# A change to a kernel

A Trainium2 kernel in raw Bass. Each change is traced through the code before it is run; then its result is given, and at the end why.

## The inputs

From the reference program:

~~~python
kernel_name = 'mk_recurrent_d1_jaxref_r8_4167d1'
~~~

The reference program's inputs, by name, type and shape:

~~~text
L0_attn_x: float32 [2, 1024, 128]
L0_attn_W_qkv: float32 [4, 128, 3072]
L0_attn_W_r: float32 [4, 128, 1024]
L0_attn_W_o: float32 [4, 1024, 128]
L0_attn_u: float32 [16, 64]
L0_attn_v: float32 [16, 64]
L0_attn_ln1_g: float32 [4, 128]
L0_attn_ln1_b: float32 [4, 128]
L0_attn_W_ff1: float32 [4, 128, 512]
L0_attn_b_ff1: float32 [4, 512]
L0_attn_W_ff2: float32 [4, 512, 128]
L0_attn_b_ff2: float32 [4, 128]
L0_attn_ln2_g: float32 [4, 128]
L0_attn_ln2_b: float32 [4, 128]
L0_ffn_w_router: float32 [8, 128]
L0_ffn_w_up: float32 [8, 512, 128]
L0_ffn_b_up: float32 [8, 512]
L0_ffn_w_down: float32 [8, 128, 512]
L0_ffn_b_down: float32 [8, 128]
~~~

## The kernel

This version passes the check below. Parts that the changes do not touch are left out, as marked.

~~~python
from contextlib import ExitStack
import concourse.bass as bass
from concourse import mybir
LAYERS, BATCH, SEQ, D, HEADS, DH, FF = 4, 2, 1024, 128, 16, 64, 512
EXPERTS, UP = 8, 512
PAIRS = HEADS // 2
# ... lines 7 to 16 stand in the diff
    f32r = mybir.dt.float32r
    ALU = mybir.AluOpType
    ACT = mybir.ActivationFunctionType
    AX = mybir.AxisListType.X
    SCALE = DH ** -0.5
    EPS = 1e-5
    ctx = ExitStack()
    with ctx:
        def sb(name, shape, dt=f32):
            return ctx.enter_context(nc.sbuf_tensor(name, shape, dt))
        def sem(name):
            return ctx.enter_context(nc.semaphore(name))
# ... lines 29 to 32 left out
        c_dram = nc.dram_tensor("c_scratch", [HEADS, 2, SEQ], f32).ap()
        rowsum_dram = nc.dram_tensor("rowsum_scratch", [PAIRS, 2, SEQ], f32).ap()
# ... lines 35 to 40 left out
        hT = sb("hT", [D, SEQ])
        h_hi = sb("h_hi", [D, SEQ], f32r)
        h_lo = sb("h_lo", [D, SEQ], f32r)
        big = sb("big", [128, 8 * SEQ])
# ... lines 45 to 50 left out
        q1 = sb("q1", [128, 2, 2, SEQ], f32r)
        q2 = sb("q2", [128, 2, 2, SEQ], f32r)
        k1 = sb("k1", [128, 2, 2, SEQ], f32r)
        k2 = sb("k2", [128, 2, 2, SEQ], f32r)
        qm = sb("qm", [128, 2, SEQ], f32r)
        kq_hi = sb("kq_hi", [128, 2, SEQ], f32r)
        kq_lo = sb("kq_lo", [128, 2, SEQ], f32r)
        v_slot = sb("v_slot", [128, 2, KT, 128])
# ... lines 59 to 65 stand in the diff
        rc_hi = sb("rc_hi", [128, 128], f32r)
        rc_lo = sb("rc_lo", [128, 128], f32r)
        rrow = sb("rrow", [2 * HEADS, SEQ], f32r)
# ... lines 69 to 71 left out
        rs_l = sb("rs_l", [128, 4])
# ... lines 73 to 80 stand in the diff
        lg = sb("lg", [128, 16, EXPERTS])
        w_rt = sb("w_rt", [D, EXPERTS])
        tie = sb("tie", [128, EXPERTS, EXPERTS])
        rt1 = sb("rt1", [128, 16, EXPERTS])
# ... lines 85 to 91 stand in the diff
        xT = flat_acc[:, 0:SEQ]
        yT = flat_probs[:, 0:SEQ].rearrange("p (t n) -> p t n", n=128)
        xn = big[:, 0:TOK]
        gacc = big[:, TOK:2 * TOK]
        gate_b = [big[:, TOK * (2 + i):TOK * (3 + i)] for i in range(2)]
# ... lines 97 to 104 left out
        bank = [ctx.enter_context(nc.psum_tensor(f"bank{i}", [128, HALF], f32)) for i in range(4)]
        mxp = ctx.enter_context(nc.psum_tensor("mxp", [128, 2, HALF], f32))
        pv = ctx.enter_context(nc.psum_tensor("pv", [128, HALF], f32))
        pj = ctx.enter_context(nc.psum_tensor("pj", [128, HALF], f32))
        acc_bank = [pv, pj]
        consts = sem("consts_loaded")
        ready0 = sem("constants_ready")
        seeded = sem("semaphores_seeded")
        x_in = sem("x_loaded")
        ln_t, ln_var, ln_rs, ln_y, ln_b, ln_out = (sem(s) for s in (
            "ln_transposed", "ln_variance", "ln_rstd", "ln_normalised", "ln_back", "ln_out"))
        dve_chain, act_chain = sem("dve_chain"), sem("act_chain")
        xn_out = sem("xn_stored")
        lg_done, route_ln, route_ex, route_g, route_tr, route_cp, route_out = (sem(s) for s in (
            "logits", "route_sub", "route_exp", "route_gates", "route_transposed", "route_copied", "route_stored"))
        e_in = [sem("expert_loaded0"), sem("expert_loaded1")]
# ... lines 121 to 135 stand in the diff
        add_done = [sem("sum_added0"), sem("sum_added1")]
        pv_ev, sum_mm, sum_cp, sum_out = sem("pv_evacuated"), sem("sum_mm"), sem("sum_copied"), sem("sums_stored")
        rc_in, rc_chain, rc_done, rrow_in = sem("sums_loaded"), sem("rc_chain"), sem("rc_done"), sem("rc_rows")
# ... lines 139 to 146 stand in the diff
        @block.sync
        def _(sp):
            for s, k in SEEDS:
                sp.sem_inc(s, k)
            sp.sem_inc(seeded, 1)
# ... lines 152 to 155 left out
            sp.dma_start(st_rT, a["rT"]).then_inc(consts, 16)
# ... lines 157 to 166 left out
            with sp.Fori(0, EXPERTS // 2) as ep:
                for s in range(2):
# ... lines 169 to 173 left out
                    sp.dma_start(gate_b[s], route_dram[bass.ds(e, 1), :].broadcast_to([128, TOK])).then_inc(e_in[s], 16)
# ... lines 175 to 179 left out
            def load_w(m, l, p):
                sp.wait_ge(w_split, m + 1)
                sp.wait_ge(seeded, 1)
                sp.dma_start(w_raw[:, 0:2, :], a["W_qkv"][l, :, 0:2 * SEQ].rearrange(
                    "d (t a n) -> d t a n", t=2, n=128)[:, :, p, :]).then_inc(wraw_in, 16)
# ... lines 185 to 208 stand in the diff
            def m_rows(m, s, half):
                sp.wait_ge(m_split, 2 * m + half + 1)
                for h in range(2):
# ... lines 212 to 266 stand in the diff
                    sp.dma_start(raw(rrow[0:HEADS, :]), raw(rc_hi[:, :])).then_inc(rrow_in, 16)
                    sp.dma_start(raw(rrow[HEADS:2 * HEADS, :]), raw(rc_lo[:, :])).then_inc(rrow_in, 16)
                sp.wait_ge(ln_out, 4 * b * LAYERS + 4 * LAYERS + 4)
                sp.dma_start(st_wv, a["xT"].rearrange("d (b n) -> d b n", b=BATCH)[:, b, :]).then_inc(fin_in, 16)
                sp.dma_start(st_wk, g_dram[b]).then_inc(fin_in, 16)
                sp.wait_ge(fin_done, 2 * b + 4)
                sp.dma_start(out_t.rearrange("d (b n) -> d b n", b=BATCH)[:, b, :], st_t0).then_inc(res_out, 16)
            sp.wait_ge(res_out, BATCH * 16 + 16)
        @block.tensor
        def _(pe):
            def ln(H, half):
                for i in range(4):
                    t = half * 4 + i
                    last = nc.tensor.transpose(mxp[:, half, i * 128:(i + 1) * 128], xT[:, t * 128:(t + 1) * 128], ident[:, :])
                last.then_inc(ln_t, 1)
            def ln_back(H, half):
                pe.wait_ge(ln_y, H + 1)
                for i in range(4):
                    last = nc.tensor.transpose(mxp[:, half, i * 128:(i + 1) * 128], yT[:, half * 4 + i, :], ident[:, :])
# ... lines 286 to 302 left out
            for t in range(16):
                last = nc.tensor.transpose(bank[t // 4][0:EXPERTS, (t % 4) * 128:(t % 4 + 1) * 128], lg[:, t, :], ident[:, :])
# ... lines 305 to 307 left out
            with pe.Fori(0, EXPERTS // 2) as ep:
                for s in range(2):
# ... lines 310 to 315 left out
                    def down(tc):
                        pe.wait_ge(mo_acc, e * 4 + tc + 7)
                        pe.wait_ge(gelu_done, (e * 4 + tc) * 4 + 8)
                        for f in range(4):
                            last = nc.tensor.matmul(acc_bank[tc % 2][:, :], e_dn[s][:, f, :], e_h[tc % 2][:, f, :],
                                                    start=(f == 0), stop=(f == 3))
                        last.then_inc(down_done, 1)
                    pe.wait_ge(e_in[s], ep * 64 + 64)
                    up(0)
                    for tc in range(4):
# ... lines 326 to 334 stand in the diff
                ops = [(w_hi, w, h_hi), (w_hi, w, h_lo), (w_lo, w, h_hi)]
                if kind == "k":
                    ops += [(w_hi, 2, r_hi), (w_hi, 2, r_lo), (w_lo, 2, r_hi)]
                for j, (wt, k, x) in enumerate(ops):
                    last = nc.tensor.matmul(pj[:, :], wt[:, k, :], x[:, cols], start=(j == 0), stop=(j == len(ops) - 1))
# ... lines 340 to 358 stand in the diff
                                 start=False, stop=True).then_inc(st_done, 1)
            def sums(n, half):
                for h in range(2):
# ... lines 362 to 387 stand in the diff
                        pe.wait_ge(pv_ev, 2 * n + half + 1)
                    if step == 0:
# ... lines 390 to 424 stand in the diff
                            pe.wait_ge(v_ev, 16 * g + i - 3)
                        b_i = (i + 2) % 4
                        if i in (2, 3):
# ... lines 428 to 434 stand in the diff
                        max_tile(n0, 0, t)
                        t += 1
# ... lines 437 to 450 stand in the diff
                        if i < 2 * PAIRS:
                            if i >= 4:
                                pe.wait_ge(vec_norm, 2 * PAIRS * g + i - 3)
                            nc.tensor.matmul(bank[i % 4][:, :], sel[:, i // 2, :], rrow[:, (i % 2) * HALF:(i % 2 + 1) * HALF],
                                             start=True, stop=True).then_inc(bc_mm, 1)
                        if i >= 3:
                            o = i - 3
                            pe.wait_ge(vec_norm, 2 * PAIRS * g + o + 1)
                            last = nc.tensor.matmul(acc_bank[o % 2][:, :], w_o[:, o // 2, :],
                                                    vecT[:, o // 2, (o % 2) * HALF:(o % 2 + 1) * HALF],
# ... lines 461 to 467 left out
                    for half in range(2):
                        ln_back(H + half, half)
                        pe.wait_ge(ln_out, H + half + 1)
                        hs = slice(half * HALF, (half + 1) * HALF)
# ... lines 472 to 488 left out
        def _(act):
# ... lines 490 to 510 left out
            with act.Fori(0, EXPERTS // 2) as ep:
                for s in range(2):
                    e = ep * 2 + s
                    act.wait_ge(e_in[s], ep * 64 + 64)
                    for tc in range(4):
                        act.wait_ge(down_done, e * 4 + tc + 1)
                        for f in range(4):
                            act.wait_ge(up_done, (e * 4 + tc) * 4 + f + 1)
                            nc.scalar.activation(e_h[tc % 2][:, f, :], bank[f][:, :], ACT.Gelu,
                                                 bias=bias_e[:, s, f:f + 1]).then_inc(gelu_done, 1)
            act.wait_ge(mo_acc, 4 * EXPERTS + 8)
# ... lines 522 to 550 stand in the diff
                    act.wait_ge(sum_out, 32 * n + 1)
                nc.scalar.activation(srow[:, half * HALF:(half + 1) * HALF], pj[:, :], ACT.Copy).then_inc(sum_cp, 1)
            with act.Fori(0, BATCH) as b:
                with act.Fori(0, LAYERS) as l:
                    g = b * LAYERS + l
# ... lines 556 to 570 stand in the diff
                        if i >= 4 and c == 0:
                            act.wait_ge(v_out[t % 2], 64 * g + 16 * (t // 2))
                        nc.scalar.activation((st_t0, st_t1)[t % 2][:, c * HALF:(c + 1) * HALF], bank[(i + 2) % 4][:, :],
                                             ACT.Copy).then_inc(v_ev, 1)
# ... lines 575 to 585 stand in the diff
                        ln(H + half, half, None)
                    for half in range(2):
                        hs = slice(half * HALF, (half + 1) * HALF)
                        ln_finish(H + half, half, hT[:, hs], par[:, 0:1], par[:, 1:2])
                        for f in range(4):
                            act.wait_ge(f1_mm, 8 * g + 4 * half + f + 1)
                            nc.scalar.activation(hid[:, f, hs], bank[f][:, :], ACT.Relu, bias=par[:, 5 + f:6 + f])\
                                .then_inc(f1_act, 1)
                    for half in range(2):
                        hs = slice(half * HALF, (half + 1) * HALF)
# ... lines 596 to 599 left out
                    for half in range(2):
                        hs = slice(half * HALF, (half + 1) * HALF)
                        ln_finish(H + 2 + half, half, hT[:, hs], par[:, 2:3], par[:, 3:4])
        @block.vector
        def _(dve):
# ... lines 605 to 667 left out
            with dve.Fori(0, EXPERTS // 2) as ep:
                for s in range(2):
                    e = ep * 2 + s
                    dve.wait_ge(e_in[s], ep * 64 + 64)
                    for tc in range(4):
# ... lines 673 to 675 left out
                        nc.vector.scalar_tensor_tensor(e_tmp, acc_bank[tc % 2][:, :], bias_e[:, s, 4:5], gate_b[s][:, ts],
                                                       op0=ALU.add, op1=ALU.mult).then_inc(wc_chain, 1)
                        dve.wait_ge(wc_chain, e * 4 + tc + RC + 1)
                        nc.vector.tensor_tensor(gacc[:, ts], gacc[:, ts], e_tmp, ALU.add).then_inc(mo_acc, 1)
            dve.wait_ge(sig, 1)
            nc.vector.tensor_tensor(gacc, gacc, gate_b[0], ALU.mult).then_inc(gfin, 1)
            WC0 = RC + 4 * EXPERTS
            def lo_half(m, i):
                kq, c = i // 2, i % 2
                cs = slice(c * HALF, (c + 1) * HALF)
                dve.wait_ge(hi_done, 4 * m + i + 1)
# ... lines 687 to 715 stand in the diff
                        nc.vector.tensor_copy(ac, pr).then_inc(add_done[0], 1)
# ... lines 717 to 752 stand in the diff
                    nc.vector.tensor_copy(rc_hi[:, :], rc[:, :]).then_inc(rc_chain, 1)
                    dve.wait_ge(rc_chain, 2 * g + 2)
                    nc.vector.tensor_tensor(rc_lo[:, :], rc[:, :], rc_hi[:, :].bitcast(f32), ALU.subtract).then_inc(rc_done, 1)
                    dve.wait_ge(pv_ev, 2 * (n0 + PAIRS) + 1)
                    for i in range(2 * PAIRS):
                        v = vecT[:, i // 2, (i % 2) * HALF:(i % 2 + 1) * HALF]
                        dve.wait_ge(bc_mm, 2 * PAIRS * g + i + 1)
# ... lines 760 to 766 stand in the diff
                            ln(4 * g + 4 + 2 * k + half, half, None)
                dve.wait_ge(ln_out, 4 * b * LAYERS + 4 * LAYERS + 4)
                dve.wait_ge(fin_in, b * 32 + 32)
                nc.vector.tensor_tensor(st_t0, hT[:, :], st_wk, ALU.mult).then_inc(fin_done, 1)
                dve.wait_ge(fin_done, 2 * b + 3)
                nc.vector.tensor_tensor(st_t0, st_t0, st_wv, ALU.add).then_inc(fin_done, 1)
        @block.gpsimd
        def _(pool):
            pool.wait_ge(seeded, 1)
            pool.wait_ge(ready0, 3)
            def split_w(m):
                pool.wait_ge(wraw_in, 32 * m + 32)
                pool.wait_ge(proj, 4 * m + 1)
                nc.gpsimd.tensor_tensor(w_hi[:, :, :], w_raw[:, :, :], zeros[:, 0:384].rearrange("p (a n) -> p a n", a=3),
                                        ALU.add).then_inc(split_chain, 1)
# ... lines 782 to 792 stand in the diff
                        nc.gpsimd.tensor_tensor(ac, pr, zeros[:, :], ALU.add).then_inc(add_done[1], 1)
                    else:
                        pool.wait_ge(add_done[1], 16 * n + step + 2)
                        nc.gpsimd.tensor_tensor(ac, ac, pr, ALU.add).then_inc(add_done[1], 1)
                    if split2 and step == SPLIT_AT:
                        split_w(n + 2)
            with pool.Fori(0, BATCH) as b:
                with pool.Fori(0, LAYERS) as l:
# ... lines 801 to 811 stand in the diff
    ang = pos[:, None] * freq[None, :].astype(np.float32)
    return np.ascontiguousarray(np.concatenate([np.sin(ang), np.cos(ang)], axis=-1).T.astype(np.float32))
def kernel(**inputs):
# ... lines 815 to 820 left out
    sel = np.zeros((2 * HEADS, PAIRS, 128), np.float32)
# ... lines 822 to 851 left out
~~~

## The check

Each version is built for the chip and then run in the instruction-level simulator with its race detector on. The run must end, and the outputs must be finite and agree with the reference within bounds. A version can fail by a data race, a semaphore race, a deadlock, NaN or inf, wrong values, a read of memory that it has not written, or a refusal by the build. The simulator fills memory that was never written with NaN and refuses most reads of bytes that still belong to an earlier tile. The race detector takes semaphore waits and drains, with what follows from them, as order. Queue order serves between TensorE's matmuls and transposes, except in the row-tile case below; on another engine it does not order a compute instruction's write after an earlier compute instruction's read, whatever the distance. It also counts as data races, when nothing orders them, two engines on one PSUM bank and 32-partition quadrant, reads included; two matmuls from different row tiles of one tiling mode into one bank and quadrant; and two Pool instructions in which different Q7 cores both read or both write the same 16 partitions, the cores being counted from each operand's start partition. A wait on an engine's compute instruction covers its earlier compute instructions. Most reads of SBUF or PSUM bytes last written under another tensor's name are refused, padding included.

## Change 1, to the kernel above

~~~diff
--- before.py
+++ after.py
@@ -7,10 +7,13 @@
 KT = SEQ // 128
 HALF = 512
 TOK = BATCH * SEQ
-MX_TILES = 16
+MX_TILES = 32
 PROJ = [("k", 0), ("k", 1), ("q", 0), ("q", 1)]
-MX_AT = [0, 0, 0, 0, 0, 0, 1, 2, 1, 2, 1, 2, 1, 2, 2, 2]
-SPLIT_AT = 6
+PROJ_AT = {6: 0, 7: 1, 11: 2, 13: 3}
+MX_AT = [0, 0, 0, 2, 3, 2, 3, 2, 3, 2, 3, 2, 3, 2, 3, 2]
+SPLIT_AT = 3
+EXP0 = 64
+TAIL_AT = 1
 SUM_AT = 9
 def build(nc, a, out_t):
     f32 = mybir.dt.float32
@@ -59,7 +62,8 @@
         w_raw = sb("w_raw", [D, 3, 128])
         w_hi = sb("w_hi", [D, 3, 128], f32r)
         w_lo = sb("w_lo", [D, 3, 128], f32r)
-        mx = sb("mx", [128, 2, 2, 4])
+        mx = sb("mx", [128, 2, 2, 4, 2])
+        mx_all = sb("mx_all", [128, 2, 2, 4])
         m_hl = sb("m_hl", [128, 2, 2, 2, 4], f32r)
         srow = sb("srow", [128, SEQ])
         rc = sb("rc", [128, 128])
@@ -73,8 +77,7 @@
         rs_y = sb("rs_y", [128, 4])
         rs_t = sb("rs_t", [128, 3, 4])
         rstd = sb("rstd", [128, 4])
-        c_hi = sb("c_hi", [HEADS, SEQ], f32r)
-        c_lo = sb("c_lo", [HEADS, SEQ], f32r)
+        c_hl = sb("c_hl", [HEADS, 2, SEQ], f32r)
         wku = sb("wku", [D, HEADS])
         wrv = sb("wrv", [D, HEADS])
         bias_e = sb("bias_e", [128, 2, 5])
@@ -85,7 +88,7 @@
         rt2 = sb("rt2", [128, 16, EXPERTS])
         rt3 = sb("rt3", [128, 16])
         vecT = big[:, :].rearrange("p (a n) -> p a n", a=PAIRS)
-        st_wv, st_wk, st_wr, st_rT, st_u, st_v, st_t0, st_t1 = (big[:, SEQ * i:SEQ * (i + 1)] for i in range(8))
+        st_wv, st_rT, st_t0, st_t1, st_wk, st_wr, st_u, st_v = (big[:, SEQ * i:SEQ * (i + 1)] for i in range(8))
         hid = big[:, 0:4 * SEQ].rearrange("p (f n) -> p f n", f=4)
         flat_acc = acc[:, :, :, :].rearrange("p a b n -> p (a b n)")
         flat_probs = probs[:, :, :].rearrange("p a n -> p (a n)")
@@ -121,15 +124,15 @@
         up_done, gelu_done, down_done, mo_acc = (sem(s) for s in ("up_done", "gelu_done", "down_done", "expert_added"))
         sig, gfin, g_out = sem("sigmoid_done"), sem("gate_final"), sem("gate_stored")
         h_in = sem("h_loaded")
-        layer_in, weights_in = sem("stage_a_loaded"), sem("layer_weights_loaded")
+        cw_in, layer_in, weights_in = sem("c_weights_loaded"), sem("stage_a_loaded"), sem("layer_weights_loaded")
         hh_done, hl_done = sem("h_hi_done"), sem("h_lo_done")
         wc_done, wc_chain = sem("c_weights_done"), sem("c_weights_chain")
         c_mm, c_hi_done, c_lo_done, c_out = sem("c_mm"), sem("c_hi_done"), sem("c_lo_done"), sem("c_stored")
         v_mm, v_ev, v_out = sem("v_mm"), sem("v_evacuated"), [sem("v_stored0"), sem("v_stored1")]
         wraw_in, w_split, proj = sem("w_raw_loaded"), sem("w_split"), sem("projected")
         hi_done, lo_done = sem("proj_hi_done"), sem("proj_lo_done")
-        dup_k, dup_q, v_in = sem("k_tiles_written"), sem("q_tiles_written"), sem("v_slot_loaded")
-        m_chain, split_chain = sem("m_hi_done"), sem("w_hi_done")
+        max_tiles, score_tiles, v_in = sem("max_tiles_written"), sem("score_tiles_written"), sem("v_slot_loaded")
+        m_chain, split_chain = sem("m_chain"), sem("w_hi_done")
         mx_mm, mx_red, m_split = sem("max_tile"), sem("max_reduced"), sem("max_split")
         m_row = [sem("m_rows0"), sem("m_rows1")]
         st_done, exp_done, pv_done = sem("scores"), sem("exps"), sem("pv_step")
@@ -139,8 +142,9 @@
         bc_mm, vec_norm, op_done, x1_done = sem("rc_broadcast"), sem("vec_normalised"), sem("out_projected"), sem("residual_done")
         f1_mm, f1_act, f2_mm, x2_done = sem("ff1_mm"), sem("ff1_act"), sem("ff2_mm"), sem("ff2_out")
         fin_in, fin_mul, fin_done, res_out = sem("final_loaded"), sem("final_mul"), sem("final_done"), sem("result_stored")
-        SEEDS = [(exp_done, 4), (pv_done, 2), (add_done[0], 2), (add_done[1], 2), (sum_cp, 1), (pv_ev, 1),
-                 (sum_mm, 3), (sum_out, 1), (dup_k, 1), (dup_q, 1), (mx_mm, 1), (mx_red, 1),
+        SEEDS = [(exp_done, EXP0 + 4), (pv_done, 2), (add_done[0], 2), (add_done[1], 2), (sum_cp, 1), (pv_ev, 1),
+                 (sum_mm, 3), (sum_out, 1), (max_tiles, 1), (score_tiles, 1), (mx_mm, 1), (mx_red, 2),
+                 (st_done, 1), (op_done, 1),
                  (proj, 1), (w_split, 1), (m_row[0], 1), (m_row[1], 1),
                  (mo_acc, 8), (gelu_done, 4), (down_done, 2), (fin_done, 2), (res_out, 16)]
         block = ctx.enter_context(nc.Block())
@@ -185,24 +189,21 @@
                 sp.dma_start(w_raw[:, 2, :], a["W_r"][l].rearrange("d (a n) -> d a n", n=128)[:, p, :]).then_inc(wraw_in, 16)
             def raw(x):
                 return x.bitcast(f32)
-            def k_tiles(m, p, s):
-                sp.wait_ge(lo_done, 4 * m + 2)
-                sp.wait_ge(sum_mm, 2 * m + 1)
+            def tiles(m, s, c_rows):
+                sp.wait_ge(lo_done, 4 * m + 4)
+                sp.wait_ge(mx_mm, 32 * m + 1)
                 for h in range(2):
-                    hi, lo = (raw(x[64 * h:64 * h + 64, 0, :]) for x in (kq_hi, kq_lo))
-                    sp.dma_start(raw(k1[0:64, s, h, :]), hi).then_inc(dup_k, 16)
-                    sp.dma_start(raw(k1[64:128, s, h, :]), lo).then_inc(dup_k, 16)
-                    sp.dma_start(raw(k2[0:64, s, h, :]), hi).then_inc(dup_k, 16)
-                    sp.dma_start(raw(k2[64:66, s, h, :]), c_dram[2 * p + h]).then_inc(dup_k, 16)
-            def q_tiles(m, s):
-                sp.wait_ge(lo_done, 4 * m + 4)
-                sp.wait_ge(mx_mm, 16 * m + 1)
+                    hs = slice(64 * h, 64 * h + 64)
+                    sp.dma_start(raw(k2[0:64, s, h, :]), raw(kq_hi[hs, 0, :])).then_inc(max_tiles, 16)
+                    sp.dma_start(raw(qm[0:64, h, :]), raw(kq_hi[hs, 1, :])).then_inc(max_tiles, 16)
+                    c_rows(h)
                 for h in range(2):
-                    hi, lo = (raw(x[64 * h:64 * h + 64, 1, :]) for x in (kq_hi, kq_lo))
-                    sp.dma_start(raw(qm[0:64, h, :]), hi).then_inc(dup_q, 16)
-                    sp.dma_start(raw(q1[0:64, s, h, :]), hi).then_inc(dup_q, 16)
-                    sp.dma_start(raw(q1[64:128, s, h, :]), hi).then_inc(dup_q, 16)
-                    sp.dma_start(raw(q2[0:64, s, h, :]), lo).then_inc(dup_q, 16)
+                    hs = slice(64 * h, 64 * h + 64)
+                    sp.dma_start(raw(k1[0:64, s, h, :]), raw(kq_hi[hs, 0, :])).then_inc(score_tiles, 16)
+                    sp.dma_start(raw(k1[64:128, s, h, :]), raw(kq_lo[hs, 0, :])).then_inc(score_tiles, 16)
+                    sp.dma_start(raw(q1[0:64, s, h, :]), raw(kq_hi[hs, 1, :])).then_inc(score_tiles, 16)
+                    sp.dma_start(raw(q1[64:128, s, h, :]), raw(kq_hi[hs, 1, :])).then_inc(score_tiles, 16)
+                    sp.dma_start(raw(q2[0:64, s, h, :]), raw(kq_lo[hs, 1, :])).then_inc(score_tiles, 16)
             def load_v(g, m, p, s):
                 sp.dma_start(v_slot[:, s, :, :], v_dram.rearrange(
                     "t k (a n) -> k t a n", n=128)[:, :, p, :]).then_inc(v_in, 16)
@@ -212,55 +213,74 @@
                     for i in range(2):
                         sp.dma_start(raw(q2[66 + i:67 + i, s, h, half * HALF:(half + 1) * HALF]),
                                      raw(m_hl[:, half, h, i, :])).then_inc(m_row[half], 16)
-            def unit(g, l, p, s, prep, split2):
+            def store_sums(n, p):
+                sp.wait_ge(sum_cp, 2 * n + 3)
+                sp.wait_ge(seeded, 1)
+                for h in range(2):
+                    sp.dma_start(rowsum_dram.rearrange("a h n -> h a n")[h, p, :], srow[64 * h:64 * h + 1, :]).then_inc(sum_out, 16)
+            def unit(g, l, p, s, prev=True, proj2=True, nxt=True):
                 n = g * PAIRS + p
-                if split2:
+                if proj2:
                     load_w(n + 2, l, p + 2)
-                if prep:
-                    k_tiles(n + 1, p + 1, 1 - s)
-                    q_tiles(n + 1, 1 - s)
+                if nxt:
+                    sp.wait_ge(st_done, 32 * n + 1)
+                    tiles(n + 1, 1 - s, lambda h: sp.dma_start(
+                        raw(k2[64:66, 1 - s, h, :]), c_dram[2 * p + 2 + h]).then_inc(max_tiles, 16))
+                    sp.wait_ge(pv_done, 16 * n + 2)
+                    sp.wait_ge(seeded, 1)
                     load_v(g, n + 1, p + 1, 1 - s)
+                if prev:
+                    store_sums(n - 1, p - 1)
+                if nxt:
                     m_rows(n + 1, 1 - s, 0)
                     m_rows(n + 1, 1 - s, 1)
-                sp.wait_ge(sum_cp, 2 * n + 3)
-                for h in range(2):
-                    sp.dma_start(rowsum_dram.rearrange("a h n -> h a n")[h, p, :], srow[64 * h:64 * h + 1, :]).then_inc(sum_out, 16)
             with sp.Fori(0, BATCH) as b:
                 sp.wait_ge(res_out, 16 * b + 16)
                 sp.wait_ge(fin_done, 2 * b + 2)
                 sp.dma_start(hT[:, :], xn_dram[b]).then_inc(h_in, 16)
                 with sp.Fori(0, LAYERS) as l:
                     g = b * LAYERS + l
+                    load_w(g * PAIRS, l, 0)
+                    sp.wait_ge(op_done, 2 * g + 1)
+                    sp.dma_start(st_wk, a["W_qkv"][l, :, SEQ:2 * SEQ]).then_inc(cw_in, 16)
+                    sp.dma_start(st_u, a["u"].broadcast_to([128, SEQ])).then_inc(cw_in, 16)
+                    sp.dma_start(st_wr, a["W_r"][l]).then_inc(cw_in, 16)
+                    sp.dma_start(st_v, a["v"].broadcast_to([128, SEQ])).then_inc(cw_in, 16)
                     sp.wait_ge(ln_out, 4 * g + 4)
-                    load_w(g * PAIRS, l, 0)
-                    sp.dma_start(st_wk, a["W_qkv"][l, :, SEQ:2 * SEQ]).then_inc(layer_in, 16)
-                    sp.dma_start(st_wr, a["W_r"][l]).then_inc(layer_in, 16)
-                    sp.dma_start(st_u, a["u"].broadcast_to([128, SEQ])).then_inc(layer_in, 16)
-                    sp.dma_start(st_v, a["v"].broadcast_to([128, SEQ])).then_inc(layer_in, 16)
+                    sp.wait_ge(seeded, 1)
                     sp.dma_start(st_rT, a["rT"]).then_inc(layer_in, 16)
                     sp.dma_start(st_wv, a["W_qkv"][l, :, 2 * SEQ:3 * SEQ]).then_inc(layer_in, 16)
+                    load_w(g * PAIRS + 1, l, 1)
                     sp.dma_start(w_o[:, :, :], a["W_o"][l].rearrange("(a p) d -> p a d", p=128)).then_inc(weights_in, 16)
                     sp.dma_start(w_f1[:, :], a["W_ff1"][l]).then_inc(weights_in, 16)
                     sp.dma_start(w_f2[:, :, :], a["W_ff2"][l].rearrange("(c p) d -> p c d", p=128)).then_inc(weights_in, 16)
                     sp.dma_start(par[:, :], a["par"][l]).then_inc(weights_in, 16)
-                    load_w(g * PAIRS + 1, l, 1)
                     sp.wait_ge(c_lo_done, 2 * g + 2)
                     sp.wait_ge(c_hi_done, 2 * g + 2)
-                    sp.dma_start(c_dram[:, 0, :], raw(c_hi[:, :])).then_inc(c_out, 16)
-                    sp.dma_start(c_dram[:, 1, :], raw(c_lo[:, :])).then_inc(c_out, 16)
-                    sp.wait_ge(c_out, 32 * g + 32)
-                    k_tiles(g * PAIRS, 0, 0)
-                    q_tiles(g * PAIRS, 0)
+                    def first_c(h):
+                        sp.dma_start(raw(k2[64:66, 0, h, :]), raw(c_hl[h:h + 1, :, :])).then_inc(max_tiles, 16)
+                    tiles(g * PAIRS, 0, first_c)
+                    sp.dma_start(c_dram[:, 0, :], raw(c_hl[:, 0, :])).then_inc(c_out, 16)
+                    sp.dma_start(c_dram[:, 1, :], raw(c_hl[:, 1, :])).then_inc(c_out, 16)
                     m_rows(g * PAIRS, 0, 0)
                     for i in range(2):
                         sp.wait_ge(v_out[i], 64 * g + 64)
                     load_v(g, g * PAIRS, 0, 0)
                     m_rows(g * PAIRS, 0, 1)
-                    with sp.Fori(0, PAIRS // 2 - 1) as j:
-                        unit(g, l, j * 2, 0, True, True)
-                        unit(g, l, j * 2 + 1, 1, True, True)
-                    unit(g, l, PAIRS - 2, 0, True, False)
-                    unit(g, l, PAIRS - 1, 1, False, False)
+                    sp.wait_ge(c_out, 32 * g + 32)
+                    sp.wait_ge(seeded, 1)
+                    with sp.Fori(0, 1) as p:
+                        unit(g, l, p, 0, prev=False)
+                    with sp.Fori(0, 2) as j:
+                        unit(g, l, j * 2 + 1, 1)
+                        unit(g, l, j * 2 + 2, 0)
+                    with sp.Fori(5, 6) as p:
+                        unit(g, l, p, 1)
+                    with sp.Fori(6, 7) as p:
+                        unit(g, l, p, 0, proj2=False)
+                    with sp.Fori(7, 8) as p:
+                        unit(g, l, p, 1, proj2=False, nxt=False)
+                    store_sums(g * PAIRS + 7, 7)
                     sp.wait_ge(sum_out, 32 * PAIRS * (g + 1) + 1)
                     sp.dma_start(rc[:, :], rowsum_dram.rearrange("a h (c n) -> (a h c) n", n=128)).then_inc(rc_in, 16)
                     sp.wait_ge(rc_done, g + 1)
@@ -326,9 +346,9 @@
                         if tc < 3:
                             up(tc + 1)
                         down(tc)
-            def project(m, i):
+            def project(m, i, after=(1, 2, 3)):
                 kind, c = PROJ[i]
-                if i:
+                if i in after:
                     pe.wait_ge(lo_done, 4 * m + i)
                 cols = slice(c * HALF, (c + 1) * HALF)
                 w = 1 if kind == "k" else 0
@@ -340,19 +360,18 @@
                 last.then_inc(proj, 1)
             def max_tile(m, s, t):
                 if t == 0:
-                    pe.wait_ge(dup_k, 128 * m + 129)
-                    pe.wait_ge(dup_q, 128 * m + 129)
-                half, h, j = t // 8, t // 4 % 2, t % 4
-                pe.wait_ge(mx_red, 16 * m + t + 1)
+                    pe.wait_ge(max_tiles, 96 * m + 97)
+                half, h, j, c = t // 16, t // 8 % 2, t // 2 % 4, t % 2
+                pe.wait_ge(mx_red, 32 * m + t + 1)
                 w = qm[0:66, h, half * HALF:(half + 1) * HALF].rearrange("p (q j) -> p j q", j=4)[:, j, :]
-                for c in range(2):
-                    last = nc.tensor.matmul(mxp[:, c, :], w, k2[0:66, s, h, c * HALF:(c + 1) * HALF], start=True, stop=True)
-                last.then_inc(mx_mm, 1)
+                nc.tensor.matmul(mxp[:, c, :], w, k2[0:66, s, h, c * HALF:(c + 1) * HALF],
+                                 start=True, stop=True).then_inc(mx_mm, 1)
             def scores(n, s, i):
                 half, kt, h = i // 16, i // 2 % 8, i % 2
                 if i % 16 == 0:
                     pe.wait_ge(m_row[half], 64 * n + 65)
-                pe.wait_ge(exp_done, 32 * n + i + 1)
+                    pe.wait_ge(score_tiles, 160 * n + 161)
+                pe.wait_ge(exp_done, EXP0 + 32 * n + i + 1)
                 ks, qs = slice(kt * 128, (kt + 1) * 128), slice(half * HALF, (half + 1) * HALF)
                 nc.tensor.matmul(bank[i % 4][:, :], k1[:, s, h, ks], q1[:, s, h, qs], start=True, stop=False)
                 nc.tensor.matmul(bank[i % 4][:, :], k2[0:68, s, h, ks], q2[0:68, s, h, qs],
@@ -362,26 +381,30 @@
                     pe.wait_ge(add_done[h], 16 * n + 8 * half + 10)
                     last = nc.tensor.matmul(pj[64 * h:64 * h + 64, :], ones[:, :], acc[:, half, h, :], start=True, stop=True)
                 last.then_inc(sum_mm, 1)
-            def unit(g, p, s, prep):
+            def unit(g, p, s, prev=True, proj2=True, nxt=True):
                 n = g * PAIRS + p
                 t = 0
                 for step in range(16):
                     half, kt = step // 8, step % 8
-                    if prep and step == 0:
-                        pe.wait_ge(w_split, n + 3)
-                        pe.wait_ge(sum_cp, 2 * n + 1)
-                    if prep and step < 4:
-                        project(n + 1, step)
-                    if prep and MX_AT[step] > 1:
+                    tiles = MX_AT[step] if nxt else 0
+                    if proj2 and step in PROJ_AT:
+                        i = PROJ_AT[step]
+                        if i == 0:
+                            pe.wait_ge(w_split, n + 4)
+                            pe.wait_ge(sum_cp, 2 * n + 1)
+                        if i == 2:
+                            pe.wait_ge(sum_cp, 2 * n + 2)
+                        project(n + 2, i, after=(1, 3))
+                    if tiles > 0:
                         max_tile(n + 1, 1 - s, t)
                         t += 1
                     if step < 15:
                         scores(n, s, 2 * step + 2)
                         scores(n, s, 2 * step + 3)
-                    elif prep:
+                    elif nxt:
                         scores(n + 1, 1 - s, 0)
                         scores(n + 1, 1 - s, 1)
-                    if prep and MX_AT[step] > 0:
+                    if tiles > 1:
                         max_tile(n + 1, 1 - s, t)
                         t += 1
                     if kt == 0:
@@ -390,35 +413,41 @@
                         pe.wait_ge(v_in, 16 * n + 16)
                     for h in range(2):
                         i = 2 * step + h
-                        pe.wait_ge(exp_done, 32 * n + i + 5)
+                        pe.wait_ge(exp_done, EXP0 + 32 * n + i + 5)
                         last = nc.tensor.matmul(pv[64 * h:64 * h + 64, :], v_slot[:, s, kt, 64 * h:64 * h + 64],
                                                 probs[:, i % 4, :], start=(kt == 0), stop=(kt == 7))
                     last.then_inc(pv_done, 1)
+                    if tiles > 2:
+                        max_tile(n + 1, 1 - s, t)
+                        t += 1
+                    if prev and step == TAIL_AT:
+                        if nxt:
+                            pe.wait_ge(lo_done, 4 * n + 8)
+                        pe.wait_ge(sum_cp, 2 * n)
+                        sums(n - 1, 1)
                     if step == SUM_AT:
-                        if prep:
-                            pe.wait_ge(lo_done, 4 * n + 8)
+                        if proj2:
+                            pe.wait_ge(lo_done, 4 * n + 10)
                         pe.wait_ge(sum_cp, 2 * n + 1)
                         sums(n, 0)
-                pe.wait_ge(sum_cp, 2 * n + 2)
-                sums(n, 1)
             with pe.Fori(0, BATCH) as b:
                 with pe.Fori(0, LAYERS) as l:
                     g = b * LAYERS + l
                     n0 = g * PAIRS
                     pe.wait_ge(ln_out, 4 * g + 4)
-                    pe.wait_ge(hh_done, g + 1)
-                    pe.wait_ge(hl_done, g + 1)
                     pe.wait_ge(w_split, n0 + 2)
                     for i in range(4):
+                        if i < 2:
+                            pe.wait_ge(hh_done, 2 * g + i + 1)
+                            pe.wait_ge(hl_done, 2 * g + i + 1)
                         project(n0, i)
-                        if i == 1:
-                            pe.wait_ge(wc_done, g + 1)
-                            for half in range(2):
-                                hs = slice(half * HALF, (half + 1) * HALF)
-                                nc.tensor.matmul(bank[half][0:HEADS, :], wku[:, :], hT[:, hs], start=True, stop=False)
-                                nc.tensor.matmul(bank[half][0:HEADS, :], wrv[:, :], st_rT[:, hs], start=False, stop=True)\
-                                    .then_inc(c_mm, 1)
-                    pe.wait_ge(layer_in, 96 * g + 96)
+                    pe.wait_ge(layer_in, 32 * g + 32)
+                    pe.wait_ge(wc_done, g + 1)
+                    for half in range(2):
+                        hs = slice(half * HALF, (half + 1) * HALF)
+                        nc.tensor.matmul(bank[half][0:HEADS, :], wku[:, :], hT[:, hs], start=True, stop=False)
+                        nc.tensor.matmul(bank[half][0:HEADS, :], wrv[:, :], st_rT[:, hs], start=False, stop=True)\
+                            .then_inc(c_mm, 1)
                     t = 0
                     for i in range(16):
                         if i >= 4:
@@ -428,7 +457,15 @@
                             pe.wait_ge(c_lo_done, 2 * g + i - 1)
                         nc.tensor.matmul(bank[b_i][:, :], hT[:, (i // 2) * 128:(i // 2 + 1) * 128],
                                          st_wv[:, (i % 2) * HALF:(i % 2 + 1) * HALF], start=True, stop=True).then_inc(v_mm, 1)
-                        if i >= 6:
+                        if i >= 7:
+                            for _ in range(2):
+                                max_tile(n0, 0, t)
+                                t += 1
+                    pe.wait_ge(w_split, n0 + 3)
+                    for i in range(4):
+                        pe.wait_ge(lo_done, 4 * (n0 + 1) + i)
+                        project(n0 + 1, i, after=())
+                        if t < MX_TILES:
                             max_tile(n0, 0, t)
                             t += 1
                     while t < MX_TILES:
@@ -437,14 +474,22 @@
                     pe.wait_ge(v_ev, 16 * g + 16)
                     scores(n0, 0, 0)
                     scores(n0, 0, 1)
-                    with pe.Fori(0, PAIRS // 2 - 1) as j:
-                        unit(g, j * 2, 0, True)
-                        unit(g, j * 2 + 1, 1, True)
-                    unit(g, PAIRS - 2, 0, True)
-                    unit(g, PAIRS - 1, 1, False)
+                    with pe.Fori(0, 1) as p:
+                        unit(g, p, 0, prev=False)
+                    with pe.Fori(0, 2) as j:
+                        unit(g, j * 2 + 1, 1)
+                        unit(g, j * 2 + 2, 0)
+                    with pe.Fori(5, 6) as p:
+                        unit(g, p, 1)
+                    with pe.Fori(6, 7) as p:
+                        unit(g, p, 0, proj2=False)
+                    with pe.Fori(7, 8) as p:
+                        unit(g, p, 1, proj2=False, nxt=False)
+                    pe.wait_ge(sum_cp, 2 * (n0 + 7) + 2)
+                    sums(n0 + 7, 1)
                     pe.wait_ge(rrow_in, 32 * g + 32)
                     pe.wait_ge(weights_in, 64 * g + 64)
-                    pe.wait_ge(exp_done, 32 * (n0 + PAIRS) + 4)
+                    pe.wait_ge(exp_done, EXP0 + 32 * (n0 + PAIRS) + 4)
                     pe.wait_ge(sum_cp, 2 * (n0 + PAIRS) + 1)
                     pe.wait_ge(pv_ev, 2 * (n0 + PAIRS) + 1)
                     for i in range(2 * PAIRS + 3):
@@ -522,29 +567,33 @@
             nc.scalar.activation(gate_b[0], gacc, ACT.Sigmoid).then_inc(sig, 1)
             def hi_half(m, i):
                 kq, c = i // 2, i % 2
-                if i % 2 == 0:
-                    act.wait_ge((dup_k, dup_q)[kq], 128 * m + 1)
+                if i == 0:
+                    act.wait_ge(max_tiles, 96 * m + 1)
+                    act.wait_ge(score_tiles, 160 * m + 1)
                 act.wait_ge(proj, 4 * m + i + 2)
                 nc.scalar.activation(kq_hi[:, kq, c * HALF:(c + 1) * HALF], pj[:, :], ACT.Copy).then_inc(hi_done, 1)
-            def unit(g, p, s, prep):
+            def unit(g, p, prev=True, proj2=True):
                 n = g * PAIRS + p
                 for step in range(16):
-                    half, kt = step // 8, step % 8
                     act.wait_ge(pv_done, 16 * n + step + 1)
                     for h in range(2):
                         act.wait_ge(add_done[h], 16 * n + step + 1)
                         i = 2 * step + h
-                        act.wait_ge(st_done, 32 * n + i + 1)
+                        act.wait_ge(st_done, 32 * n + i + 2)
                         nc.scalar.activation(probs[:, i % 4, :], bank[i % 4][:, :], ACT.Exp, scale=SCALE).then_inc(exp_done, 1)
-                    if prep and step < 4:
-                        hi_half(n + 1, step)
-                    if step == SUM_AT:
+                    if prev and step == 0:
+                        evacuate(n - 1, p - 1, 1)
+                    if step == 8:
+                        evacuate(n, p, 0)
+                    if proj2 and step in PROJ_AT:
+                        hi_half(n + 2, PROJ_AT[step])
+                    if prev and step == TAIL_AT + 1:
+                        sum_copy(n - 1, 1)
+                    if step == SUM_AT + 1:
                         sum_copy(n, 0)
-                    if kt == 7:
-                        act.wait_ge(pv_done, 16 * n + step + 3)
-                        nc.scalar.activation(big[:, bass.ds(p * SEQ + half * HALF, HALF)],
-                                             pv[:, :], ACT.Copy).then_inc(pv_ev, 1)
-                sum_copy(n, 1)
+            def evacuate(n, p, half):
+                act.wait_ge(pv_done, 16 * n + 8 * half + 10)
+                nc.scalar.activation(big[:, bass.ds(p * SEQ + half * HALF, HALF)], pv[:, :], ACT.Copy).then_inc(pv_ev, 1)
             def sum_copy(n, half):
                 act.wait_ge(sum_mm, 2 * n + half + 4)
                 if half == 0:
@@ -556,15 +605,15 @@
                     n0 = g * PAIRS
                     act.wait_ge(h_in, b * 16 + 16)
                     act.wait_ge(ln_out, 4 * g + 4)
-                    nc.scalar.activation(h_hi[:, :], hT[:, :], ACT.Copy).then_inc(hh_done, 1)
-                    for i in range(2):
+                    for half in range(2):
+                        hs = slice(half * HALF, (half + 1) * HALF)
+                        nc.scalar.activation(h_hi[:, hs], hT[:, hs], ACT.Copy).then_inc(hh_done, 1)
+                    for i in range(4):
                         hi_half(n0, i)
                     for half in range(2):
                         act.wait_ge(c_mm, 2 * g + half + 1)
-                        nc.scalar.activation(c_hi[:, half * HALF:(half + 1) * HALF], bank[half][0:HEADS, :], ACT.Copy)\
+                        nc.scalar.activation(c_hl[:, 0, half * HALF:(half + 1) * HALF], bank[half][0:HEADS, :], ACT.Copy)\
                             .then_inc(c_hi_done, 1)
-                    for i in range(2, 4):
-                        hi_half(n0, i)
                     for i in range(16):
                         t, c = i // 2, i % 2
                         act.wait_ge(v_mm, 16 * g + i + 1)
@@ -575,11 +624,20 @@
                         if c:
                             act.wait_ge(v_ev, 16 * g + i + 1)
                             act.dma_start(v_dram[t], (st_t0, st_t1)[t % 2]).then_inc(v_out[t % 2], 16)
-                    with act.Fori(0, PAIRS // 2 - 1) as j:
-                        unit(g, j * 2, 0, True)
-                        unit(g, j * 2 + 1, 1, True)
-                    unit(g, PAIRS - 2, 0, True)
-                    unit(g, PAIRS - 1, 1, False)
+                    for i in range(4):
+                        hi_half(n0 + 1, i)
+                    with act.Fori(0, 1) as p:
+                        unit(g, p, prev=False)
+                    with act.Fori(0, 4) as j:
+                        unit(g, j + 1)
+                    with act.Fori(5, 6) as p:
+                        unit(g, p)
+                    with act.Fori(6, 7) as p:
+                        unit(g, p, proj2=False)
+                    with act.Fori(7, 8) as p:
+                        unit(g, p, proj2=False)
+                    evacuate(n0 + 7, 7, 1)
+                    sum_copy(n0 + 7, 1)
                     H = 4 * g + 4
                     act.wait_ge(weights_in, 64 * g + 64)
                     for half in range(2):
@@ -687,29 +745,30 @@
                 nc.vector.tensor_tensor(kq_lo[:, kq, cs], pj[:, :], kq_hi[:, kq, cs].bitcast(f32), ALU.subtract)\
                     .then_inc(lo_done, 1)
             def max_reduce(m, t):
-                half, h, j = t // 8, t // 4 % 2, t % 4
-                dve.wait_ge(mx_mm, 16 * m + t + 2)
-                nc.vector.reduce_max(mx[:, half, h, j:j + 1], mxp[:, :, :].rearrange("p c n -> p (c n)"), AX).then_inc(mx_red, 1)
-                if t % 8 == 7:
-                    dve.wait_ge(mx_red, 16 * m + t + 2)
+                half, h, j, c = t // 16, t // 8 % 2, t // 2 % 4, t % 2
+                dve.wait_ge(mx_mm, 32 * m + t + 2)
+                nc.vector.reduce_max(mx[:, half, h, j, c:c + 1], mxp[:, c, :], AX).then_inc(mx_red, 1)
+                if t % 16 == 15:
+                    dve.wait_ge(mx_red, 32 * m + t + 3)
+                    nc.vector.tensor_tensor(mx_all[:, half, :, :], mx[:, half, :, :, 0], mx[:, half, :, :, 1],
+                                            ALU.max).then_inc(m_chain, 1)
+                    dve.wait_ge(m_chain, 4 * m + 2 * half + 1)
                     dve.wait_ge(m_row[half], 64 * m + 1)
-                    nc.vector.tensor_scalar(m_hl[:, half, :, 0, :], mx[:, half, :, :], -1.0, None, ALU.mult).then_inc(m_chain, 1)
-                    dve.wait_ge(m_chain, 2 * m + half + 1)
-                    nc.vector.scalar_tensor_tensor(m_hl[:, half, :, 1, :], mx[:, half, :, :], -1.0,
+                    nc.vector.tensor_scalar(m_hl[:, half, :, 0, :], mx_all[:, half, :, :], -1.0, None, ALU.mult).then_inc(m_chain, 1)
+                    dve.wait_ge(m_chain, 4 * m + 2 * half + 2)
+                    nc.vector.scalar_tensor_tensor(m_hl[:, half, :, 1, :], mx_all[:, half, :, :], -1.0,
                                                    m_hl[:, half, :, 0, :].bitcast(f32), op0=ALU.mult,
                                                    op1=ALU.subtract).then_inc(m_split, 1)
-            def unit(g, p, s, prep):
+            def unit(g, p, proj2=True, nxt=True):
                 n = g * PAIRS + p
                 t = 0
                 for step in range(16):
                     half, kt = step // 8, step % 8
-                    if prep and MX_AT[step] > 1:
+                    tiles = MX_AT[step] if nxt else 0
+                    for _ in range(min(tiles, 2)):
                         max_reduce(n + 1, t)
                         t += 1
-                    if prep and MX_AT[step] > 0:
-                        max_reduce(n + 1, t)
-                        t += 1
-                    dve.wait_ge(exp_done, 32 * n + 2 * step + 5)
+                    dve.wait_ge(exp_done, EXP0 + 32 * n + 2 * step + 5)
                     pr, ac = probs[:, 2 * step % 4, :], acc[:, half, 0, :]
                     if kt == 0:
                         dve.wait_ge(sum_mm, 2 * n + half + 2)
@@ -717,36 +776,47 @@
                     else:
                         dve.wait_ge(add_done[0], 16 * n + step + 2)
                         nc.vector.tensor_tensor(ac, ac, pr, ALU.add).then_inc(add_done[0], 1)
-                    if prep and step < 4:
-                        lo_half(n + 1, step)
+                    if proj2 and step in PROJ_AT:
+                        lo_half(n + 2, PROJ_AT[step])
+                    if tiles > 2:
+                        max_reduce(n + 1, t)
+                        t += 1
             with dve.Fori(0, BATCH) as b:
                 with dve.Fori(0, LAYERS) as l:
                     g = b * LAYERS + l
                     n0 = g * PAIRS
-                    dve.wait_ge(hh_done, g + 1)
-                    nc.vector.tensor_tensor(h_lo[:, :], hT[:, :], h_hi[:, :].bitcast(f32), ALU.subtract).then_inc(hl_done, 1)
-                    dve.wait_ge(layer_in, 96 * g + 96)
+                    for half in range(2):
+                        hs = slice(half * HALF, (half + 1) * HALF)
+                        dve.wait_ge(hh_done, 2 * g + half + 1)
+                        nc.vector.tensor_tensor(h_lo[:, hs], hT[:, hs], h_hi[:, hs].bitcast(f32), ALU.subtract).then_inc(hl_done, 1)
+                    lo_half(n0, 0)
+                    dve.wait_ge(cw_in, 64 * g + 64)
                     for i, (w, uv, o) in enumerate(((st_wk, st_u, wku), (st_wr, st_v, wrv))):
-                        nc.vector.tensor_tensor((st_t0, st_t1)[i], w, uv, ALU.mult).then_inc(wc_chain, 1)
+                        nc.vector.tensor_tensor(w, w, uv, ALU.mult).then_inc(wc_chain, 1)
+                        lo_half(n0, i + 1)
                         dve.wait_ge(wc_chain, WC0 + 2 * g + i + 1)
-                        last = nc.vector.tensor_reduce(o[:, :], (st_t0, st_t1)[i].rearrange("p (h d) -> p h d", d=DH), AX, ALU.add)
+                        last = nc.vector.tensor_reduce(o[:, :], w.rearrange("p (h d) -> p h d", d=DH), AX, ALU.add)
                     last.then_inc(wc_done, 1)
-                    for i in range(2):
-                        lo_half(n0, i)
+                    lo_half(n0, 3)
                     for half in range(2):
                         dve.wait_ge(c_hi_done, 2 * g + half + 1)
                         hs = slice(half * HALF, (half + 1) * HALF)
-                        nc.vector.tensor_tensor(c_lo[:, hs], bank[half][0:HEADS, :], c_hi[:, hs].bitcast(f32), ALU.subtract)\
+                        nc.vector.tensor_tensor(c_hl[:, 1, hs], bank[half][0:HEADS, :], c_hl[:, 0, hs].bitcast(f32), ALU.subtract)\
                             .then_inc(c_lo_done, 1)
-                    for i in range(2, 4):
-                        lo_half(n0, i)
-                    for t in range(MX_TILES):
+                    for t in range(18):
                         max_reduce(n0, t)
-                    with dve.Fori(0, PAIRS // 2 - 1) as j:
-                        unit(g, j * 2, 0, True)
-                        unit(g, j * 2 + 1, 1, True)
-                    unit(g, PAIRS - 2, 0, True)
-                    unit(g, PAIRS - 1, 1, False)
+                    for i in range(4):
+                        lo_half(n0 + 1, i)
+                        max_reduce(n0, 18 + i)
+                    for t in range(22, MX_TILES):
+                        max_reduce(n0, t)
+                    with dve.Fori(0, 3) as j:
+                        unit(g, j * 2)
+                        unit(g, j * 2 + 1)
+                    with dve.Fori(6, 7) as p:
+                        unit(g, p, proj2=False)
+                    with dve.Fori(7, 8) as p:
+                        unit(g, p, proj2=False, nxt=False)
                     dve.wait_ge(rc_in, 16 * g + 16)
                     nc.vector.reciprocal(rc[:, :], rc[:, :]).then_inc(rc_chain, 1)
                     dve.wait_ge(rc_chain, 2 * g + 1)
@@ -760,7 +830,7 @@
                         nc.vector.tensor_tensor(v, bank[i % 4][:, :], v, ALU.mult).then_inc(vec_norm, 1)
                     for half in range(2):
                         hs = slice(half * HALF, (half + 1) * HALF)
-                        dve.wait_ge(op_done, 2 * g + half + 1)
+                        dve.wait_ge(op_done, 2 * g + half + 2)
                         nc.vector.tensor_tensor(xT[:, hs], acc_bank[half][:, :], hT[:, hs], ALU.add).then_inc(x1_done, 1)
                     for k in range(2):
                         for half in range(2):
@@ -782,11 +852,11 @@
                 pool.wait_ge(split_chain, m + 1)
                 nc.gpsimd.tensor_tensor(w_lo[:, :, :], w_raw[:, :, :], w_hi[:, :, :].bitcast(f32), ALU.subtract)\
                     .then_inc(w_split, 1)
-            def unit(g, p, s, split2):
+            def unit(g, p, split2):
                 n = g * PAIRS + p
                 for step in range(16):
                     half, kt = step // 8, step % 8
-                    pool.wait_ge(exp_done, 32 * n + 2 * step + 6)
+                    pool.wait_ge(exp_done, EXP0 + 32 * n + 2 * step + 6)
                     pr, ac = probs[:, (2 * step + 1) % 4, :], acc[:, half, 1, :]
                     if kt == 0:
                         pool.wait_ge(sum_mm, 2 * n + half + 2)
@@ -801,11 +871,13 @@
                     g = b * LAYERS + l
                     split_w(g * PAIRS)
                     split_w(g * PAIRS + 1)
-                    with pool.Fori(0, PAIRS // 2 - 1) as j:
-                        unit(g, j * 2, 0, True)
-                        unit(g, j * 2 + 1, 1, True)
-                    unit(g, PAIRS - 2, 0, False)
-                    unit(g, PAIRS - 1, 1, False)
+                    with pool.Fori(0, 3) as j:
+                        unit(g, j * 2, True)
+                        unit(g, j * 2 + 1, True)
+                    with pool.Fori(6, 7) as p:
+                        unit(g, p, False)
+                    with pool.Fori(7, 8) as p:
+                        unit(g, p, False)
 def position_encoding(np):
     pos = np.arange(SEQ - 1, -1, -1, dtype=np.float32)
     freq = np.float32(1.0) / np.power(np.float32(10000.0), np.arange(0, D, 2, dtype=np.float32) / np.float32(D))
~~~

### Trace

1. Hunks in order.
- Constants: `MX_TILES` 32, `PROJ_AT`, new `MX_AT`, `SPLIT_AT`, `EXP0`, `TAIL_AT`.
- SBUF: `mx` gains an axis, `mx_all` is added, `c_hi`/`c_lo` merge into `c_hl`, the `st_*` views of `big` are permuted.
- Semaphores: `cw_in`, `max_tiles`, `score_tiles`, and new seeds.
- SP: `tiles`, `store_sums`, earlier `load_w` and c-weight loads, loops split.
- PE: per-bank `max_tile`, `project(n+2)` two units ahead, delayed `sums(n-1,1)`.
- ACT: `evacuate`, `sum_copy` moved, `h_hi` in halves.
- DVE: per-bank `max_reduce`, in-place c-weight products.
- Pool: loops only.

2. Unit ranges. SP, PE and ACT run unit 0, then 1 to 4, then 5, 6, 7 (`j*2+1`, `j*2+2` for j=0,1; ACT `j + 1` for j=0..3). DVE and Pool run 0 to 5 by pairs, then 6, 7. `proj2` holds for 0 to 5 on SP, PE, ACT and DVE; Pool's `split2` also 0 to 5. `MX_AT` sums to 7*2 + 6*3 = 32 on PE and DVE alike. The prologue gives 9*2 + 4 + 10 = 32, and DVE 18 + 4 + 10. All agree.

3. Can a max tile overwrite a bank being reduced? PE waits `mx_red, 32*m+t+1` with seed 2, so tiles to t-2 are reduced, and t-2 is the same bank c. DVE reads only `mxp[:, c, :]` after `mx_mm, 32*m+t+2`, seed 1, so tile t is complete. For t=0, tile 30 of the former unit is done. PE writes one bank while DVE reads the other, which the PSUM page of the Trainium skill allows.

4. `mx` to `mx_all` to `m_hl`. At t=15 the wait is 32m+18: seed 2 plus 16 reductions. `m_chain` rises twice per half, and the waits 4m+2half+1 and +2 match. Is the next write of `mx_all` ordered after the old `scalar_tensor_tensor` read? That op raises `m_split`; SP waits for it in `m_rows(m-1)` before `tiles(m)`, whose DMAs gate `max_tile` and thus DVE. Closed on both halves.

5. Tile DMAs. `max_tiles` gets 3*2*16 = 96 per unit, `score_tiles` 5*2*16 = 160; PE's 96m+97 and 160n+161 are full counts with seed 1. Slot 1-s was last read by unit n-1's scores: `st_done, 32*n+1` with seed 1 means all 32n scores are done. `qm`: `mx_mm, 32*m+1` means all earlier max tiles are done. `kq_hi`/`kq_lo`: `hi_half` i=0 waits for both semaphores at the former unit's full count, and `lo_half` follows `hi_done`.

6. Can increments of `tiles(n+1)` fill a wait meant for `tiles(n)`? `tiles(n+1)` needs `lo_done, 4*(n+1)+4`, which needs `hi_half(n+1,0)`, which waited `score_tiles` at 160(n+1)+1. So the earlier count had fully landed, also for n0 where PE reaches its wait late.

7. `pj`, unit n middle. Step 1: `sums(n-1,1)` after `lo_done 4n+8` and `sum_cp 2n`. Step 6: project i=0 after `sum_cp 2n+1`, so (n-1,1) is copied. Step 7: i=1 waits lo 1. Step 9: `lo_done 4n+10`, then `sums(n,0)`. Step 11: `sum_cp 2n+2`. Step 13: lo 3. Unit 0 has no tail: is project(n0+1,3) still being read by `lo_half` at its step 6? DVE runs `lo_half(n0+1,3)` before `max_reduce(n0,21)`, and PE's later max tiles (t=31 needs tile 29 reduced) cover that. In units 6 and 7 the last project was drained by unit 6's tail wait.

8. Order of waits as a cycle? PE step 7 needs `lo_half` at DVE step 6, which needs ACT's exps 12, 13, whose scores were issued at step 5. ACT step 10 `sum_copy(n,0)` waits `sum_out 32n+1`, from SP's `store_sums(n-1)`, which needs `sum_cp 2n+1` from ACT step 2. SP ahead of it needs only `w_split n+3`, `lo_done` of n+1 and `pv_done 16n+2`. `scores(n+1,0)` at step 15 needs `m_row[0]`, from tile 15, issued at step 8 (cumulative 2,5,7,10,12,15,17: index 15 falls at step 9). Correction: tile 15 is issued at step 9; still before 15. Half 1's rows wait for tile 31, needed only by the next unit's step 7. No cycle.

9. `pv`: `evacuate(n-1,1)` at step 0 waits 16n+2, seed 2, so 16n steps; PE's first pv waits `pv_ev 2n+1`, seed 1. Step 8: 16n+10 is 8 steps. The layer end evacuates p=7 explicitly. `load_v` waits the same 16n+2, so the slot is free.

10. Permuted `big`. c-weights go to slots 4 to 7 after `op_done, 2*g+1` with seed 1: all out projections, hence every `vecT` read, are over; `hid` is slots 0 to 3, so the feed-forward is disjoint. `st_wv`, `st_rT` still follow `ln_out`. `st_t0`, `st_t1` (slots 2, 3) are written after `v_mm`, hence after `ln_out`. Evacuation of p=2, 3 over them follows `v_out` through SP, `v_in`, PE. At g=0 slots 4 to 7 are `gate_b`: SP's gate store needs `gfin`, which covers the reads; that store's lines (175-179) are left out. At batch 1, `fin_done 2b+2` covers `st_wk`.

11. c weights. `cw_in` 4*16 = 64; DVE waits 64g+64, multiplies in place, waits `wc_chain`, reduces; PE waits `wc_done`. DVE order lo 0, product, lo 1, reduce, product, lo 2, reduce, lo 3 matches PE's four projects before the c matmuls. Does v at i=2, 3 hit a bank still read? It waits `c_lo_done 2g+i-1`.

12. `first_c`: `[1,2,SEQ]` into `[2,SEQ]`; reshaping DMAs of equal count already exist (`rrow` from `rc_hi`), and `c_hl[h]` holds hi then lo as `c_dram` does. It follows both c waits; units read `c_dram` after `c_out 32g+32`.

13. W chain: `load_w(n+2)` waits `w_split n+3`, Pool waits `proj 4(n+2)+1`, PE waits `w_split n+4`; seeds make these n+2 splits, projects through n+1, and n+3 splits. `exp_done` carries `EXP0` in every printed wait and in the seed: PE's `EXP0+32n+i+1` still means exp i-4. `st_done` +2 on ACT and `op_done` +2 on DVE match their seeds of 1.

14. Space: about 128 bytes are added per partition, `c_hl` equals its two predecessors. Sums: `srow` half 0 is rewritten after `sum_out 32n+1`, and the rc load waits 32*8*(g+1)+1 after `store_sums(…,7)`.

15. No fault was met. The riskiest access is the early c-weight load into slots 4 to 7 of `big`, closed by `sp.wait_ge(op_done, 2 * g + 1)` and, at g=0, by the gate store ahead of it on SP. The forecast is a pass, with the rest of the doubt on left-out lines.

Verdict before the run: it passes the check (chance of passing: 82 in 100).

### Result

The version failed with a semaphore race.

~~~text
SemaphoreRace: SP (I-359) increments semaphore 152:v_slot_loaded from 16 to 32 and is not ordered after PE (I-1523)'s wait for it >= 16, which can be met by SP (I-293) (incremented it to 16) and also by this update: on hardware the wait may pass after either.
~~~

## Trying a fix

The message says that SP's second `load_v` can raise `v_in` from 16 to 32 without order after PE's wait for 16. PE makes that wait, `v_in, 16 * n + 16`, at step 0 of `unit`. `load_v` for n+1 now stands behind `pv_done, 16 * n + 2`; with the seed of 2 this counts only the steps of units before n, so at n = 0 it passes at once. Nothing there follows the first load's completion or PE's wait. Before the change, `load_v` followed `q_tiles`, whose `lo_done` came from projections inside unit n. Projecting two units ahead removed that order. A repair must order the load after PE's wait. Count `16 * n + 3` includes unit n's first PV step, issued after that wait, and still covers the slot's old readers. All n share the line.

~~~diff
--- before.py
+++ after.py
@@ -227,5 +227,5 @@
                     tiles(n + 1, 1 - s, lambda h: sp.dma_start(
                         raw(k2[64:66, 1 - s, h, :]), c_dram[2 * p + 2 + h]).then_inc(max_tiles, 16))
-                    sp.wait_ge(pv_done, 16 * n + 2)
+                    sp.wait_ge(pv_done, 16 * n + 3)
                     sp.wait_ge(seeded, 1)
                     load_v(g, n + 1, p + 1, 1 - s)
~~~

PE raises `pv_done` to 16n+3 only after its `v_in` wait in unit n, so the next load's increment follows that wait. The first PV step needs exps of step 0, the already issued `load_v` for n and `pv_ev`, none of which needs a later SP command, so no cycle arises. The other DMA counts recount as closed: tiles through `hi_half`, rows through `m_split`, sums through `sum_cp`. A second fault hidden by this one, or left-out lines, remain the main risk. Chance of passing: 83 in 100.

The patched version passed the check.

The run confirms the order that count `16 * n + 3` supplies; the patched version was not run on a chip. It cures the fault. "A repair must order the load after PE's wait" is false: order after the first load's completion would also do, so `sp.wait_ge(v_in, 16 * n + 16)` ahead of `load_v` is another place. The patch gives up issuing that load before unit n's first PV step.

## Why change 1 failed

An increment that a wait for at least a count did not count is safe when it is ordered after that wait, or after the increments that the wait counted. The second V load had neither. Before the change `q_tiles` supplied the first: the projections of steps 1 to 3 stand behind PE's `v_in` wait.

A chip is exposed too: the DMA page of the Trainium skill says that two DMAs in flight on one semaphore can fill an earlier wait before its data has landed. Stale V on a chip: not run.

The trace in hindsight. Step 9 is true as far as it goes but stops short: "`load_v` waits the same 16n+2, so the slot is free." That settles the bytes of the slot, not the counter, and step 15's "No fault was met" is where the trace is false. Step 6 put the right question, "Can increments of `tiles(n+1)` fill a wait meant for `tiles(n)`?", but only for the tile semaphores; `v_in` appears in step 10 merely as a link in a chain.

The printed lines sufficed. With n=0, `w_split >= 3`, `lo_done >= 8` and `mx_mm >= 33` are met by the prologue and `st_done >= 1` by its seed, so none of the waits ahead of `load_v` in SP's `unit` helps. Step 8, which lists waits of SP within a unit, and step 13, which follows the W loads, did not ask this either. Step 8's "SP ahead of it needs only" is false besides: it leaves out `st_done, 32 * n + 1` and the `mx_mm` wait of `tiles`. Both need only scores and max tiles issued before unit n, so they close no cycle. Step 1's "Pool: loops only" is false too, since Pool's `exp_done` wait gained `EXP0`; that change is sound.

Step 6's way of closing the tiles holds: the earlier count had fully landed before the later increments were issued. The same test on `v_in` finds no wait of SP that shows the first V load landed.

To carry over. When a producer's work is moved a unit earlier, list every later DMA that was ordered through it, and for each shared counting semaphore check that the next increment follows the consumer's wait or the increments which that wait counts, not merely the consumer's last read of that slot.
